# A change to a kernel

A Trainium2 kernel in Tile for eight cores. Each change is traced through the code before it is run; then its result is given, and at the end why.

## The reference

~~~python
import numpy as np
import jax
import jax.numpy as jnp
def _softmax(x, axis=-1):
    return jax.nn.softmax(x, axis=axis)
def _gelu(x):
    return jax.nn.gelu(x, approximate=True)
def _silu(x):
    return jax.nn.silu(x)
def _sigmoid(x):
    return jax.nn.sigmoid(x)
def _layernorm(x, axis=-1, eps=1e-05):
    m = jnp.mean(x, axis=axis, keepdims=True)
    v = jnp.var(x, axis=axis, keepdims=True)
    return (x - m) / jnp.sqrt(v + eps)
def _scatter_add(tgt, idx, src, axis=0):
    return tgt.at[idx].add(src)
def _segment_sum(src, seg, n):
    return jax.ops.segment_sum(src, seg, n)
kernel_name = 'mk_pixart_resid_d1_seqx_r4_2f8f26'
def setup_float32(seed: int=0):
    np.random.seed(seed)
    _w = jnp.asarray
    def _rec_inputs():
        import jax
        import jax.numpy as jnp
        _rk = jax.random.key(0)
        x = 7.22e-05 + 1 * jax.random.normal(jax.random.fold_in(_rk, 1), (2, 1024, 256), jnp.float32)
        _lenS = 1024 - jax.random.randint(jax.random.fold_in(_rk, 7), (2,), 0, max(1, 1024 // 4) + 1, jnp.int32)
        _lenS2 = 154 - jax.random.randint(jax.random.fold_in(_rk, 8), (2,), 0, max(1, 154 // 4) + 1, jnp.int32)
        _ctx_1024P = jax.random.normal(jax.random.fold_in(_rk, 11), (2, 16, 256), jnp.float32)
        _ctx_1024c = jax.random.dirichlet(jax.random.fold_in(_rk, 511), 0.3 * jnp.ones((16,), jnp.float32), (2, 154))
        _ctx_1024t = jnp.einsum('bsk,bkd->bsd', _ctx_1024c, _ctx_1024P)
        _ctx_1024t = _ctx_1024t * jax.lax.rsqrt(jnp.mean(jnp.square(_ctx_1024t)) + 1e-12) * 0.953939
        ctx_1024 = 4.13588e-05 + 0.999923 * (_ctx_1024t + 0.3 * jax.random.normal(jax.random.fold_in(_rk, 611), (2, 154, 256), jnp.float32))
        condB_tau = jax.random.uniform(jax.random.fold_in(_rk, 12), (2,), jnp.float32, 0.0, 1.45372)
        fside_BxS2_0 = 0.0088954 + 1.00633 * jax.random.normal(jax.random.fold_in(_rk, 13), (2, 154), jnp.float32)
        return (x, ctx_1024, condB_tau, fside_BxS2_0)
    x, ctx_1024, condB_tau, fside_BxS2_0 = _rec_inputs()
    def _L0_xcond_setup():
        import jax, jax.numpy as jnp
        import numpy as np
        D_MODEL = 256
        N_HEADS = 16
        key = jax.random.key(0)
        ks = jax.random.split(key, 16)
        B, L, S, D = (4, 512, 512, D_MODEL)
        inp = {'q': jax.random.normal(ks[0], (B, L, D), jnp.float32), 'k': jax.random.normal(ks[1], (B, S, D), jnp.float32), 'v': jax.random.normal(ks[2], (B, S, D), jnp.float32), 'tau': jax.random.uniform(ks[3], (B, 1), jnp.float32, 0.5, 1.5), 'delta': jax.random.normal(ks[4], (B, S), jnp.float32)}
        s = 1.0 / np.sqrt(D)
        inp['Wq'] = jax.random.normal(ks[5], (D, D), jnp.float32) * s
        inp['bq'] = jnp.zeros((D,), jnp.float32)
        inp['Wk'] = jax.random.normal(ks[6], (D, D), jnp.float32) * s
        inp['bk'] = jnp.zeros((D,), jnp.float32)
        inp['Wv'] = jax.random.normal(ks[7], (D, D), jnp.float32) * s
        inp['bv'] = jnp.zeros((D,), jnp.float32)
        inp['Wo'] = jax.random.normal(ks[8], (D, D), jnp.float32) * s
        inp['bo'] = jnp.zeros((D,), jnp.float32)
        return inp
    _L0_xcond_all = _L0_xcond_setup()
    _L0_xcond_in = {k: v for k, v in _L0_xcond_all.items() if k in ('Wq', 'bq', 'Wk', 'bk', 'Wv', 'bv', 'Wo', 'bo')}
    del _L0_xcond_all
    def _L0_ffn_setup():
        import jax, jax.numpy as jnp
        import numpy as np
        DIM = 256
        HIDDEN = 1024
        E = 8
        B, S = (2, 1024)
        key = jax.random.key(0)
        ks = jax.random.split(key, 8)
        sd = 1.0 / np.sqrt(DIM)
        sh = 1.0 / np.sqrt(HIDDEN)
        return {'x': jax.random.normal(ks[0], (B, S, DIM), dtype=jnp.float32), 'router_w': jax.random.uniform(ks[1], (DIM, E), jnp.float32, -sd, sd), 'router_b': jax.random.uniform(ks[2], (E,), jnp.float32, -sd, sd), 'w1': jax.random.uniform(ks[3], (E, DIM, 2 * HIDDEN), jnp.float32, -sd, sd), 'b1': jax.random.uniform(ks[4], (E, 2 * HIDDEN), jnp.float32, -sd, sd), 'w2': jax.random.uniform(ks[5], (E, HIDDEN, DIM), jnp.float32, -sh, sh), 'b2': jax.random.uniform(ks[6], (E, DIM), jnp.float32, -sh, sh)}
    _L0_ffn_all = _L0_ffn_setup()
    _L0_ffn_in = {k: v for k, v in _L0_ffn_all.items() if k in ('router_w', 'router_b', 'w1', 'b1', 'w2', 'b2')}
    del _L0_ffn_all
    return {'x': x, 'ctx_1024': ctx_1024, 'condB_tau': condB_tau, 'fside_BxS2_0': fside_BxS2_0, 'L0_xcond_Wq': _L0_xcond_in['Wq'], 'L0_xcond_bq': _L0_xcond_in['bq'], 'L0_xcond_Wk': _L0_xcond_in['Wk'], 'L0_xcond_bk': _L0_xcond_in['bk'], 'L0_xcond_Wv': _L0_xcond_in['Wv'], 'L0_xcond_bv': _L0_xcond_in['bv'], 'L0_xcond_Wo': _L0_xcond_in['Wo'], 'L0_xcond_bo': _L0_xcond_in['bo'], 'L0_ffn_router_w': _L0_ffn_in['router_w'], 'L0_ffn_router_b': _L0_ffn_in['router_b'], 'L0_ffn_w1': _L0_ffn_in['w1'], 'L0_ffn_b1': _L0_ffn_in['b1'], 'L0_ffn_w2': _L0_ffn_in['w2'], 'L0_ffn_b2': _L0_ffn_in['b2']}
def reference_float32(x, ctx_1024, condB_tau, fside_BxS2_0, L0_xcond_Wq, L0_xcond_bq, L0_xcond_Wk, L0_xcond_bk, L0_xcond_Wv, L0_xcond_bv, L0_xcond_Wo, L0_xcond_bo, L0_ffn_router_w, L0_ffn_router_b, L0_ffn_w1, L0_ffn_b1, L0_ffn_w2, L0_ffn_b2):
    import jax
    import jax.numpy as jnp
    def _L0_xcond_ref(q, k, v, tau, delta, Wq, bq, Wk, bk, Wv, bv, Wo, bo):
        import jax, jax.numpy as jnp
        import numpy as np
        D_MODEL = 256
        N_HEADS = 16
        B, L, D = q.shape
        S = k.shape[1]
        H = N_HEADS
        E = D // H
        qh = (q @ Wq.T + bq).reshape(B, L, H, E)
        kh = (k @ Wk.T + bk).reshape(B, S, H, E)
        vh = (v @ Wv.T + bv).reshape(B, S, H, E)
        scale = 1.0 / np.sqrt(E).astype(np.float32)
        scores = jnp.einsum('blhe,bshe->bhls', qh, kh)
        scores = scores * tau[:, None, None, :] + delta[:, None, None, :]
        a = jax.nn.softmax(scale * scores, axis=-1)
        out = jnp.einsum('bhls,bshd->blhd', a, vh).reshape(B, L, D)
        return out @ Wo.T + bo
    def _L0_ffn_ref(x, router_w, router_b, w1, b1, w2, b2):
        import jax, jax.numpy as jnp
        import numpy as np
        DIM = 256
        HIDDEN = 1024
        E = 8
        B, S = (2, 1024)
        logits = jnp.einsum('bsd,de->bse', x, router_w) + router_b
        probs = jax.nn.softmax(logits, axis=-1)
        top1 = jnp.argmax(probs, axis=-1)
        out = jnp.zeros_like(x)
        for i in range(E):
            h = jnp.einsum('bsd,df->bsf', x, w1[i]) + b1[i]
            a, g = jnp.split(h, 2, axis=-1)
            y = jnp.einsum('bsh,hd->bsd', a * jax.nn.sigmoid(g), w2[i]) + b2[i]
            out = out + jnp.where((top1 == i)[..., None], y, 0.0)
        return out
    x = x + _L0_xcond_ref(_layernorm(x, axis=-1), ctx_1024, ctx_1024, condB_tau[:, None], fside_BxS2_0, L0_xcond_Wq, L0_xcond_bq, L0_xcond_Wk, L0_xcond_bk, L0_xcond_Wv, L0_xcond_bv, L0_xcond_Wo, L0_xcond_bo)
    x = x + _L0_ffn_ref(_layernorm(x, axis=-1), L0_ffn_router_w, L0_ffn_router_b, L0_ffn_w1, L0_ffn_b1, L0_ffn_w2, L0_ffn_b2)
    return x
_drawn_inputs = setup_float32
def setup_float32(seed=0):
    import zlib
    import numpy as np
    out = dict(_drawn_inputs(seed))
    spreads = {'L0_xcond_bq': (0.0, 0.392),
     'L0_xcond_bk': (0.0, 0.8),
     'L0_xcond_bv': (0.0, 0.1),
     'L0_xcond_bo': (0.0, 0.1)}
    factors = {'L0_ffn_b1': 5.936, 'L0_ffn_b2': 3.541}
    for name, (base, spread) in spreads.items():
        noise = np.random.default_rng([zlib.crc32(name.encode()), seed]).standard_normal(out[name].shape)
        drawn = base * np.exp(spread * noise) if base else spread * noise
        out[name] = jnp.asarray(drawn.astype(out[name].dtype))
    for name, factor in factors.items():
        out[name] = (out[name] * factor).astype(out[name].dtype)
    return out
def setup_inputs():
    return {k: jnp.asarray(v).astype(jnp.bfloat16) for k, v in setup_float32(0).items()}
def reference(**inputs):
    out = reference_float32(**{k: v.astype(jnp.float32) for k, v in inputs.items()})
    return jax.tree.map(lambda v: v.astype(jnp.bfloat16), out)
~~~

## The kernel

This version passes the check below. Lines that stand in the diff are not repeated here, as marked.

~~~python
import numpy as np
from concourse import mybir
import concourse.bass as bass
BF = mybir.dt.bfloat16
F32 = mybir.dt.float32
I32 = mybir.dt.int32
U32 = mybir.dt.uint32
F16 = mybir.dt.float16
ALU = mybir.AluOpType
ACTF = mybir.ActivationFunctionType
AX = mybir.AxisListType
S = 154
# ... lines 13 to 19 stand in the diff
    nc = tc.nc
    out = outs[0]
    x = ins["x"]
    V, A, T, G = nc.vector, nc.scalar, nc.tensor, nc.gpsimd
    with tc.sbuf_pool(name="cst", bufs=1) as cp, tc.sbuf_pool(name="wts", bufs=1) as wp, \
            tc.sbuf_pool(name="wk", bufs=2) as kp, \
            tc.psum_pool(name="ps", bufs=2) as pp:
        def tile_c(shape, dt, name):
            return cp.tile(shape, dt, name=name)
        class Chain:
            def __init__(self):
                self.prev = None
            def __call__(self, *a, **k):
                i = T.matmul(*a, skip_group_check=True, **k)
                if self.prev is not None:
                    tc.add_manual_dep(i.ins, self.prev.ins.name,
                                      mybir.DependencyInfo(mybir.DependencyClass.NoSync,
# ... lines 37 to 43 stand in the diff
        G.affine_select(out=ident[:], in_=ident[:], compare_op=ALU.is_equal, fill=0.0, base=0,
# ... lines 45 to 63 stand in the diff
        wload(nc.scalar, "Wv")
        wload(nc.sync, "Wo")
        pidx = np.arange(128)
        cf = np.zeros((128, 32), np.float32)
        cf[:, 0] = 0.25 * (pidx % 32 < 16)
        cf[:, 1] = 0.25 * (pidx % 32 == 16) + 1.0 * (pidx % 32 == 17)
        for h in range(4):
            cf[:, 2 + h] = (pidx // 32 == h)
            cf[:, 6 + h] = (pidx // 32 == h) * (pidx % 32 < 26)
        cf[:, 10:18] = np.arange(8)[None, :]
        cf[:, 18] = 1e-5
        cf[:, 19] = (pidx % 32 == 16)
        cf[:, 20] = (pidx % 32 < 16)
# ... lines 77 to 89 stand in the diff
        rowload(2, "bv")
        rowload(3, "bo")
        nc.gpsimd.dma_start(out=rw_sb[:], in_=ins["L0_ffn_router_w"][:].rearrange("(k p) e -> p k e", p=128))
        nc.gpsimd.dma_start(out=rbrow[:], in_=ins["L0_ffn_router_b"][:].rearrange("(o e) -> o e", o=1))
        nc.gpsimd.dma_start(out=b1n[:], in_=ins["L0_ffn_b1"][:].rearrange("e (m c) -> (e m) c", c=128))
        nc.gpsimd.dma_start(out=b2_sb[:], in_=ins["L0_ffn_b2"][:])
        w1t, w2t = [], []
        for e in range(8):
            t1 = wp.tile([128, 2, 2048], BF, name=f"w1_{e}")
            t2 = wp.tile([128, 8, 256], BF, name=f"w2_{e}")
            w1v = ins["L0_ffn_w1"][e].rearrange("(k p) f -> p k f", p=128)
            w2v = ins["L0_ffn_w2"][e].rearrange("(k p) f -> p k f", p=128)
            n1 = 4 if e < 3 else 2
            fw = 4096 // n1
# ... lines 104 to 110 stand in the diff
            w1t.append(t1)
            w2t.append(t2)
        TWk = tile_c([128, 2, 16, 32], BF, "TWk")
# ... lines 114 to 138 stand in the diff
                        pattern=[[1, 128]], channel_multiplier=-1)
        iota = tile_c([128, 1024], F16, "iota")
        G.iota(iota[:], pattern=[[1, 1024]], base=0, channel_multiplier=0,
# ... lines 142 to 162 stand in the diff
                for j in range(2):
                    pe_T(ps[:, k, j * 128:(j + 1) * 128], wnat[nm][:, j, k * 128:(k + 1) * 128])
            return ps
        ctxT = tile_c([128, 2, 2, S], BF, "ctxT")
        ps = pp.tile([128, 2, 2, 256], BF, name="psT", tag="tp")
# ... lines 168 to 173 stand in the diff
            G.tensor_copy(ctxR4[:, k, :, :, 0:26],
                          ctxT[:, k, :, 128:154].unsqueeze(2).to_broadcast([128, 2, 4, 26]))
        ps = wtrans("Wk")
# ... lines 177 to 184 stand in the diff
        for b in range(2):
            for k in range(2):
                pe_T(ps[:, k, b * 128:(b + 1) * 128], xn[:, b, k * 128:(k + 1) * 128])
        V.tensor_copy(xnT[:], ps[:])
# ... lines 189 to 195 stand in the diff
                   ctxT[:, k], start=(k == 0), stop=False)
            ch(ps[:], krow[:].rearrange("p h e -> p (h e)")[:, t * 128:(t + 1) * 128], drow2[:],
               start=False, stop=True)
            A.copy(Kp[:, t], ps[:])
            G.tensor_tensor(Kr[:, :, t, :, 0:26],
                            Kp[:, t, :, 128:154].unsqueeze(2).to_broadcast([128, 2, 4, 26]),
                            hmask.unsqueeze(1).unsqueeze(3).to_broadcast([128, 2, 4, 26]), op=ALU.mult)
        for t in range(4):
            qps = pp.tile([128, 256], F32, name="psQ", tag="mm")
            ch = Chain()
            for k in range(2):
                ch(qps[:], TWq[:, k].rearrange("p h e -> p (h e)")[:, t * 128:(t + 1) * 128],
                   xnT[:, k, :], start=(k == 0), stop=False)
            ch(qps[:], qrow[:].rearrange("p h e -> p (h e)")[:, t * 128:(t + 1) * 128],
               trow[:].rearrange("p b n -> p (b n)"), start=False, stop=True)
            if t % 2 == 0:
                V.tensor_copy(Qa[:, t], qps[:])
            else:
                A.copy(Qa[:, t], qps[:])
        def score_mms(b, Q):
            psr = pp.tile([128, 4, 128], F32, name="psr", tag="mm")
            psm = [pp.tile([128, 4, 128], F32, name="psm", tag=f"sc{h}", bufs=1) for h in range(4)]
            for t in range(4):
                for h in range(4):
                    T.matmul(psm[h][:, t, :], Kp[h * 32:(h + 1) * 32, t, b, 0:128],
                             Q[h * 32:(h + 1) * 32, t, :],
                             start=True, stop=True, tile_position=(h * 32, 0))
            for t in range(4):
                T.matmul(psr[:, t, :], Kr[:, b, t].rearrange("p h s -> p (h s)"), Q[:, t, :],
                         start=True, stop=True)
            pm = kp.tile([128, 4, 4, 128], BF, name="pm")
            pr = kp.tile([128, 4, 128], BF, name="pr")
            for h in range(4):
                A.activation(pm[:, h], psm[h][:], ACTF.Exp)
            A.activation(pr[:], psr[:], ACTF.Exp)
            return pm, pr
        ps_b = [score_mms(b, Qa[:, :, b * 128:(b + 1) * 128]) for b in range(2)]
        Vr = tile_c([128, 2, 4, 4, 17], BF, "Vr")
        WvT = tile_c([128, 2, 256], BF, "WvT")
        WoT = tile_c([128, 2, 272], BF, "WoT")
        ps = wtrans("Wv")
        V.tensor_copy(WvT[:], ps[:])
# ... lines 238 to 244 stand in the diff
            for k in range(2):
                ch(ps[:, 256:512], ctxR4[:, k, b].rearrange("p h s -> p (h s)"), WvT[:, k],
                   start=(k == 0), stop=(k == 1))
            V.tensor_copy(Vp[:, b, :, 0:16], ps[:, 0:256].rearrange("p (h e) -> p h e", e=16))
            V.tensor_tensor(Vr[:, b, :, :, 0:16],
                            ps[:, 256:512].rearrange("p (t h e) -> p t h e", h=4, e=16),
# ... lines 251 to 257 stand in the diff
        ch(ps[:, 1], ones[0:1, 0:128], rbrow[:], start=False, stop=True)
        rwb = tile_c([128, 2, 8], F32, "rwb")
        V.tensor_copy(rwb[:], ps[:])
        rwf = tile_c([128, 2, 8], F32, "rwf")
        rwc = tile_c([128, 2, 2, 8], BF, "rwc")
        for k in range(2):
# ... lines 264 to 270 stand in the diff
                for i in range(2):
                    ch(ps[:, m], wnat["Wo"][:, j, m * 128:(m + 1) * 128], rwc[:, i, j],
                       start=(m == 0 and j == 0 and i == 0), stop=(j == 1 and i == 1))
        wrf = tile_c([128, 2, 8], F32, "wrf")
# ... lines 275 to 285 stand in the diff
        bcb = tile_c([128, 4, 128], BF, "bcb")
        G.tensor_copy(bcb[:], bcol[:].unsqueeze(2).to_broadcast([128, 4, 128]))
        xT = tile_c([128, 2, 256], BF, "xT")
        ps = pp.tile([128, 2, 256], BF, name="psT", tag="tp")
        for b in range(2):
            for k in range(2):
                pe_T(ps[:, k, b * 128:(b + 1) * 128], x_sb[:, b, k * 128:(k + 1) * 128])
        V.tensor_copy(xT[:], ps[:])
        ps = pp.tile([128, 128], BF, name="psT", tag="tp")
        pe_T(ps[:], b1n[:])
# ... lines 296 to 302 stand in the diff
        ix8 = tile_c([128, 2, 8], U32, "ix8")
        pos0 = tile_c([128, 2], F32, "pos0")
        iot8 = tile_c([128, 8], U32, "iot8")
        capo = tile_c([1, 2, 8], BF, "capo")
        V.tensor_copy(iot8[:], cst[:, 10:18])
        V.tensor_scalar(capo[:], cst[0:1, 10:18].unsqueeze(1).to_broadcast([1, 2, 8]), float(CAP), None, op0=ALU.mult)
        rs = tile_c([128, 2, 16], F32, "rsum")
        rk = tile_c([128, 2], F32, "rk")
        SelT = tile_c([128, 8, 2, 128], BF, "SelT")
        MhT = tile_c([8, 2, 128], BF, "MhT")
        ysl = tile_c([128, 8, 256], BF, "ysl")
        fin = tile_c([128, 2, 256], BF, "fin")
        def attend(b, pm, pr):
            po = pp.tile([128, 16, 17], F32, name="po", tag="mm")
            ch = Chain()
            for h in range(4):
                for t in range(4):
                    ch(po[:, 4 * t + h, :], pm[:, h, t, :], Vp[:, b, 4 * t + h, :],
                       start=(t == 0 and h == 0), stop=False)
            for t in range(4):
                ch(po[:, 4 * t:4 * t + 4, :].rearrange("p h e -> p (h e)"), pr[:, t, :],
                   Vr[:, b, t].rearrange("p h e -> p (h e)"), start=False, stop=(t == 3))
            V.reciprocal(rs[:, b], po[:, :, 16])
            on = kp.tile([128, 16, 16], BF, name="on")
            V.tensor_tensor(on[:], po[:, :, 0:16], rs[:, b].unsqueeze(2).to_broadcast([128, 16, 16]), op=ALU.mult)
            pt = pp.tile([128, 2, 128], BF, name="pt", tag="tp")
            for k in range(2):
                pe_T(pt[:, k], on[:].rearrange("p h e -> p (h e)")[:, k * 128:(k + 1) * 128])
            V.tensor_copy(OT[:, :, b * 128:(b + 1) * 128], pt[:])
            px = pp.tile([128, 264], F32, name="px", tag=f"sc{b}", bufs=1)
# ... lines 333 to 339 stand in the diff
                for i in range(2):
                    ch(lgc, xT[:, k, b * 128:(b + 1) * 128], rwc[:, i, k], start=False, stop=False)
                    ch(lgc, bcb[:, 2 + k], rwc[:, i, k], start=False, stop=False)
            for k in range(2):
                ch(px[:], OT[:, k, b * 128:(b + 1) * 128], WoT[:, k, 0:264], start=False, stop=False)
            for k in range(2):
                ch(lgc, OT[:, k, b * 128:(b + 1) * 128], WoT[:, k, 264:272], start=False, stop=(k == 1))
            st = kp.tile([128, 6], F32, name="st2")
            mv = kp.tile([128, 2], F32, name="mv2")
            rs2 = kp.tile([128, 1], F32, name="rs2")
            nmr = kp.tile([128, 1], F32, name="nmr")
            V.bn_stats(st[:], px[:, 0:256])
            V.bn_aggr(mv[:], st[:])
            A.activation(rs2[:], mv[:, 1:2], ACTF.Ln, bias=epsc[:])
            A.activation(rs2[:], rs2[:], ACTF.Exp, scale=-0.5)
            lg = kp.tile([128, 8], F32, name="lg")
            mx8 = kp.tile([128, 8], F32, name="mx8")
            V.scalar_tensor_tensor(lg[:], lgc, rs2[:], rwb[:, 1], op0=ALU.mult, op1=ALU.add)
            V.max(mx8[:], lg[:])
            V.max_index(ix8[:, b], mx8[:], lg[:])
# ... lines 360 to 366 stand in the diff
            ch(pk[:].rearrange("p b e -> p (b e)"), ones[0:1, 0:128], capo[:].rearrange("p b e -> p (b e)"),
               start=True, stop=False)
            ch(pk[:, 0], tri[:], Mh[:, 0], start=False, stop=True)
            ch(pk[:, 1], ones[:, 0:128], Mh[:, 0], start=False, stop=False)
            ch(pk[:, 1], tri[:], Mh[:, 1], start=False, stop=True)
            rt = kp.tile([128, 2, 8], F32, name="rt")
            for b in range(2):
                V.scalar_tensor_tensor(rt[:, b], pk[:, b], 0.0, Mh[:, b], op0=ALU.add, op1=ALU.mult,
                                       accum_out=pos0[:, b:b + 1])
        def rank_only():
            G.tensor_copy(ixf[:], ix8[:, :, 0])
            G.tensor_scalar(rk[:], ixf[:], -float(CAP), None, op0=ALU.mult)
            G.tensor_tensor(rk[:], rk[:], pos0[:], op=ALU.add)
        def dispatch(cap, pos):
            ns = 8 * cap
            NH = ns // 2
            Sel = kp.tile([128, 2, ns], BF, name=f"Sel{cap}", bufs=1)
            for c in range(2):
                for b in range(2):
                    V.tensor_scalar(Sel[:, b, c * NH:(c + 1) * NH], iota[:, c * NH:(c + 1) * NH], pos[:, b:b + 1],
                                    None, op0=ALU.is_equal)
# ... lines 388 to 394 stand in the diff
                    if m == 0:
                        V.tensor_copy(Xg[:, m, c * NH:(c + 1) * NH], pg[:])
                    else:
                        A.copy(Xg[:, m, c * NH:(c + 1) * NH], pg[:])
            return Sel, Xg
        def later_round(cap, r):
            pos = kp.tile([128, 2], F32, name="pos")
            neg = kp.tile([128, 2], F32, name="neg")
            if r:
                V.tensor_scalar(rk[:], rk[:], -float(cap), None, op0=ALU.add)
            V.tensor_scalar(neg[:], rk[:], 0.0, 8192.0, op0=ALU.is_lt, op1=ALU.mult)
            V.tensor_scalar(pos[:], rk[:], float(cap), 8192.0, op0=ALU.is_ge, op1=ALU.mult)
            V.tensor_tensor(pos[:], pos[:], rk[:], op=ALU.add)
            V.tensor_tensor(pos[:], pos[:], neg[:], op=ALU.add)
            V.scalar_tensor_tensor(pos[:], ixf[:], float(cap), pos[:], op0=ALU.mult, op1=ALU.add)
            return pos
        def slot_major(cap, Sel):
            for e2 in range(4):
                pt = pp.tile([128, 4, 128], BF, name="pst2", tag="tp")
                for i in range(2):
                    for b in range(2):
                        e = 2 * e2 + i
                        pe_T(pt[0:cap, 2 * i + b, :], Sel[:, b, e * cap:(e + 1) * cap])
                V.tensor_copy(SelT[0:cap, 2 * e2:2 * e2 + 2].rearrange("p e b n -> p (e b) n"), pt[0:cap])
            pt = pp.tile([8, 2, 128], BF, name="pst3", tag="tp")
            for b in range(2):
                pe_T(pt[:, b], Mh[:, b])
            V.tensor_copy(MhT[:], pt[:])
        def experts(cap, Sel, Xg, b2, last):
            fin_ps = pp.tile([128, 2, 256], F32, name="finps", bufs=1, tag="sc0")
            fch = Chain()
            for e in range(8):
                act = kp.tile([128, 8, cap], BF, name=f"act{cap}")
                for half in range(2):
                    pa = pp.tile([128, 4, cap], F32, name="pa", tag="mm")
                    pgt = pp.tile([128, 4, cap], F32, name="pgt", tag="tp")
                    for i in range(4):
                        m = half * 4 + i
                        for k in range(2):
                            T.matmul(pgt[:, i], w1t[e][:, k, 1024 + m * 128:1024 + (m + 1) * 128],
                                     Xg[:, k, e * cap:(e + 1) * cap], start=(k == 0), stop=(k == 1))
                        for k in range(2):
                            T.matmul(pa[:, i], w1t[e][:, k, m * 128:(m + 1) * 128],
                                     Xg[:, k, e * cap:(e + 1) * cap], start=(k == 0), stop=(k == 1))
                    sg = kp.tile([128, 4, cap], BF, name=f"sg{cap}")
                    for i in range(4):
                        m = half * 4 + i
                        A.activation(sg[:, i], pgt[:, i], ACTF.Sigmoid, bias=b1T[:, e, 8 + m:9 + m])
                    for i in range(4):
                        m = half * 4 + i
                        V.scalar_tensor_tensor(act[:, m], pa[:, i], b1T[:, e, m:m + 1], sg[:, i],
                                               op0=ALU.add, op1=ALU.mult)
                if e == 0:
                    slot_major(cap, Sel)
                py = pp.tile([128, 256], F32, name="py", tag=f"sc{1 + e % 2}", bufs=1)
                for m in range(8):
                    T.matmul(py[0:cap], act[:, m], w2t[e][:, m], start=(m == 0), stop=(m == 7))
                A.copy(ysl[0:cap, e], py[0:cap])
                for b in range(2):
                    fch(fin_ps[:, b], SelT[0:cap, e, b], ysl[0:cap, e], start=(e == 0 and b == 0),
                        stop=(not b2 and e == 7))
            if b2:
                for b in range(2):
                    fch(fin_ps[:, b], MhT[:, b], b2_sb[:], start=False, stop=(b == 1))
            for b in range(2):
                V.tensor_tensor(fin[:, b] if last else x1[:, b], fin_ps[:, b], x1[:, b], op=ALU.add)
        def exact_scores(b):
            Qf = kp.tile([128, 4, 128], BF, name="Qf", bufs=1)
            Mx = kp.tile([128, 16, 32], BF, name="Mxf", bufs=1)
            V.memset(Mx[:], 0.0)
            for t in range(4):
                s1 = [pp.tile([128, S], F32, name="s1", tag=f"sc{h}", bufs=1) for h in range(4)]
                for h in range(4):
                    T.matmul(s1[h][:], Qa[h * 32:(h + 1) * 32, t, b * 128:(b + 1) * 128],
                             Kp[h * 32:(h + 1) * 32, t, b, :],
                             start=True, stop=True, tile_position=(h * 32, 0))
                for h in range(4):
                    V.tensor_reduce(out=Mx[:, 4 * t + h, 17:18], in_=s1[h][:], axis=AX.X, op=ALU.max)
            pmx = pp.tile([128, 4, 128], BF, name="pmx", tag="tp")
            for t in range(4):
# ... lines 475 to 484 stand in the diff
        bad = tile_c([128, 4], F32, "bad")
        G.tensor_scalar(okm[:], rs[:].rearrange("p b h -> p (b h)"), 1e-20, None, op0=ALU.is_ge)
        G.tensor_scalar(okm2[:], rs[:].rearrange("p b h -> p (b h)"), 1e20, None, op0=ALU.is_le)
        G.tensor_tensor(okm[:], okm[:], okm2[:], op=ALU.mult)
        V.tensor_reduce(out=bad[:, 0:1], in_=okm[:], axis=AX.X, op=ALU.min)
        V.tensor_scalar(bad[:, 1:3], rk[:], float(CAP), None, op0=ALU.is_ge)
        badb = tile_c([128, 2], BF, "badb")
        V.tensor_scalar(badb[:, 0:1], bad[:, 0:1], -1.0, 1.0, op0=ALU.mult, op1=ALU.add)
        V.tensor_tensor(badb[:, 1:2], bad[:, 1:2], bad[:, 2:3], op=ALU.add)
        pfl = pp.tile([1, 2], F32, name="pfl", tag="mm")
        T.matmul(pfl[:], ones[:, 0:1], badb[:], start=True, stop=True)
        fli = tile_c([1, 1], I32, "fli")
        flf = tile_c([1, 1], F32, "flf")
        V.tensor_reduce(out=flf[:], in_=pfl[:], axis=AX.X, op=ALU.add)
        V.tensor_copy(fli[:], flf[:])
        flag = nc.values_load(fli[0:1, 0:1], min_val=0, max_val=1024)
# ... lines 501 to 507 stand in the diff
                pos = later_round(128, r)
                Sel, Xg = dispatch(128, pos)
                experts(128, Sel, Xg, r == 0, r == 1)
        every = tile_c([128, 2, 8, 256], BF, "every")
        with tc.collective(replica_groups=[list(range(8))], shared_outs=[every[:]], sems=2) as cc:
            for b in range(2):
                cc.remote_dma_broadcast_einops(every[:, b], fin[:, b], remote_sem=cc.sems[b],
                                               repeat="R p f -> S p R f")
            for b in range(2):
                cc.wait_inc(cc.sems[b], 16, acquire=[every[:, b]])
        for b in range(2):
            (nc.sync if b == 0 else nc.scalar).dma_start(
                out=out[b].rearrange("(r p) d -> p r d", p=128), in_=every[:, b])
~~~

## The check

Each version is built for the chip and then run in the instruction-level simulator with its race detector on. The run must end, and the outputs must be finite and agree with the reference within bounds. A version can fail by a data race, a semaphore race, a deadlock, NaN or inf, wrong values, a read of memory that it has not written, or a refusal by the build. The simulator fills memory that was never written with NaN and refuses most reads of bytes that still belong to an earlier tile. Tile gives a tile its slot at its first write; tiles of one tag take their slots in the order in which the code first writes them, while other ready work may be reordered; a deadlock over slots is found when the kernel is built.

## Change 1, to the kernel above

~~~diff
--- before.py
+++ after.py
@@ -13,7 +13,7 @@
 SP = 160
 CAP = 96
 NSLOT = 8 * CAP
-NWARM = 9
+NWARM = 7
 def input_shard_spec():
     return {"x": (None, ("core_a", "core_b", "hbm"), None)}
 def kernel(tc, ins, outs):
@@ -37,7 +37,7 @@
                                                            mybir.DependencyReason.DATA), reason="bank order")
                 self.prev = i
         A.preload_act_table_set("natural_log_exp_and_others")
-        ones = tile_c([128, 512], BF, "ones")
+        ones = tile_c([128, 128], BF, "ones")
         V.memset(ones[:], 1.0)
         ident = tile_c([128, 128], BF, "ident")
         G.memset(ident[:], 1.0)
@@ -45,19 +45,19 @@
                         pattern=[[-1, 128]], channel_multiplier=1)
         warm = pp.tile([128, 512], F32, name="warm", tag="sc3", bufs=1)
         for i in range(NWARM):
-            T.matmul(warm[:], ones[:, 0:128], ones[:], start=True, stop=True)
+            T.matmul(warm[:], ones[:], ones[:].unsqueeze(1).to_broadcast([128, 4, 128]), start=True, stop=True)
         x_sb = tile_c([128, 2, 256], BF, "x_sb")
         ctx_sb = tile_c([128, 2, 256], BF, "ctx_sb")
         ctxr_sb = tile_c([26, 2, 256], BF, "ctxr_sb")
         wnat = {nm: tile_c([128, 2, 256], BF, "n" + nm) for nm in ("Wk", "Wq", "Wv", "Wo")}
         def wload(q, nm):
             q.dma_start(out=wnat[nm][:], in_=ins["L0_xcond_" + nm][:].rearrange("(j p) d -> p j d", p=128))
-        taurow = tile_c([1, 2], BF, "taurow")
-        drow2 = tile_c([2, 2, S], BF, "drow2")
-        V.memset(drow2[:], 1.0)
+        taucol = tile_c([128, 2], BF, "taucol")
+        drow2 = tile_c([128, 2, S], BF, "drow2")
+        V.memset(drow2[:].rearrange("p b s -> p (b s)").bitcast(I32), 0x3F803F80)
         nc.sync.dma_start(out=x_sb[:], in_=x[:].rearrange("b p d -> p b d"))
         nc.scalar.dma_start(out=ctx_sb[:], in_=ins["ctx_1024"][:, 0:128, :].rearrange("b p d -> p b d"))
-        nc.scalar.dma_start(out=taurow[:], in_=ins["condB_tau"][:].rearrange("(o b) -> o b", o=1))
+        nc.scalar.dma_start(out=taucol[:], in_=ins["condB_tau"][:].rearrange("(o b) -> o b", o=1).to_broadcast([128, 2]))
         wload(nc.sync, "Wk")
         nc.sync.dma_start(out=ctxr_sb[:], in_=ins["ctx_1024"][:, 128:154, :].rearrange("b p d -> p b d"))
         wload(nc.scalar, "Wq")
@@ -77,13 +77,13 @@
         cst = tile_c([128, 32], F32, "cst")
         hmask = cst[:, 2:6]
         hones = cst[:, 6:10]
-        brow = tile_c([1, 4, 256], BF, "brow")
+        brow = tile_c([128, 4, 256], BF, "brow")
         rw_sb = tile_c([128, 2, 8], BF, "rw_sb")
         rbrow = tile_c([1, 8], BF, "rbrow")
         b1n = tile_c([128, 128], BF, "b1n")
         b2_sb = tile_c([8, 256], BF, "b2_sb")
         def rowload(i, nm):
-            nc.gpsimd.dma_start(out=brow[:, i, :], in_=ins["L0_xcond_" + nm][:].rearrange("(o d) -> o d", o=1))
+            nc.gpsimd.dma_start(out=brow[0:1, i, :], in_=ins["L0_xcond_" + nm][:].rearrange("(o d) -> o d", o=1))
         nc.gpsimd.dma_start(out=drow2[0:1], in_=ins["fside_BxS2_0"][:].rearrange("(o b) s -> o b s", o=1))
         rowload(0, "bq")
         nc.gpsimd.dma_start(out=cst[:], in_=nc.inline_tensor(cf, name="cst_table")[:])
@@ -104,7 +104,7 @@
             for c in range(n1):
                 k, f0 = (c * fw) // 2048, (c * fw) % 2048
                 nc.sync.dma_start(out=t1[:, k, f0:f0 + fw], in_=w1v[:, k, f0:f0 + fw])
-            n2 = 2 if e < 3 else 1
+            n2 = 2 if e < 3 else 4 if e == 7 else 1
             for c in range(n2):
                 k8 = 8 // n2
                 nc.sync.dma_start(out=t2[:, c * k8:(c + 1) * k8], in_=w2v[:, c * k8:(c + 1) * k8])
@@ -114,25 +114,44 @@
         TWq = tile_c([128, 2, 16, 32], BF, "TWq")
         ctxR4 = tile_c([128, 2, 2, 4, 32], BF, "ctxR4")
         Kr = tile_c([128, 2, 4, 4, 32], BF, "Kr")
-        qrow = tile_c([2, 16, 32], BF, "qrow")
-        krow = tile_c([2, 16, 32], BF, "krow")
-        trow = tile_c([2, 2, 128], BF, "trow")
+        qrow = tile_c([128, 16, 32], BF, "qrow")
+        krow = tile_c([128, 16, 32], BF, "krow")
+        trow = tile_c([128, 2, 128], BF, "trow")
+        e0 = tile_c([128, 128], BF, "e0")
         epsc = tile_c([128, 1], F32, "epsc")
         Vp = tile_c([128, 2, 16, 17], BF, "Vp")
+        x1 = tile_c([128, 2, 256], F32, "x1")
+        def zero(t, *dims):
+            V.memset(t[:].rearrange(*dims).bitcast(F32), 0.0)
         V.memset(epsc[:], 1e-5)
-        V.memset(TWk[:], 0.0)
-        V.memset(TWq[:], 0.0)
-        V.memset(krow[:], 0.0)
-        V.memset(krow[:, :, 17:18], -1.0)
+        zero(TWk, "p k h e -> p (k h e)")
+        zero(TWq, "p k h e -> p (k h e)")
+        st1 = tile_c([128, 2, 6], F32, "st1")
+        mv1 = tile_c([128, 2, 2], F32, "mv1")
+        rs1 = tile_c([128, 2], F32, "rs1")
+        for b in range(2):
+            V.bn_stats(st1[:, b], x_sb[:, b])
+            V.bn_aggr(mv1[:, b], st1[:, b])
+        A.activation(rs1[:], mv1[:, :, 1], ACTF.Ln, bias=epsc[:])
+        A.activation(rs1[:], rs1[:], ACTF.Exp, scale=-0.5)
+        V.scalar_tensor_tensor(rs1[:], rs1[:], 0.25, taucol[:], op0=ALU.mult, op1=ALU.mult)
+        zero(krow, "p h e -> p (h e)")
+        V.memset(krow[0:2, :, 17:18], -1.0)
         V.memset(krow[0:1, :, 17:18], 0.0)
         V.memset(krow[0:1, :, 16:17], 1.0)
-        V.memset(qrow[:], 0.0)
-        V.memset(qrow[:, :, 16:17], 1.0)
+        zero(qrow, "p h e -> p (h e)")
+        V.memset(qrow[0:2, :, 16:17], 1.0)
         V.memset(qrow[0:1, :, 16:17], 0.0)
-        V.memset(trow[:], 0.25)
-        V.memset(ctxR4[:], 0.0)
-        V.memset(Kr[:], 0.0)
+        V.memset(trow[:].rearrange("p b n -> p (b n)").bitcast(I32), 0x3E803E80)
+        V.tensor_scalar(trow[0:1], taucol[0:1].unsqueeze(2).to_broadcast([1, 2, 128]), 0.25, None, op0=ALU.mult)
+        A.activation(Kr[:].rearrange("p b t h s -> p (b t) (h s)"), ones[:].unsqueeze(1).to_broadcast([128, 8, 128]),
+                     ACTF.Copy, scale=0.0)
+        A.activation(ctxR4[:].rearrange("p k b h s -> p (k b) (h s)"),
+                     ones[:].unsqueeze(1).to_broadcast([128, 4, 128]), ACTF.Copy, scale=0.0)
+        zero(e0, "p n -> p n")
+        V.memset(e0[0:1], 1.0)
         V.memset(Vp[:, :, :, 16:17], 1.0)
+        V.memset(brow[:, 3, :].bitcast(F32), 0.0)
         tri = tile_c([128, 128], BF, "tri")
         G.memset(tri[:], 1.0)
         G.affine_select(out=tri[:], in_=tri[:], compare_op=ALU.is_gt, fill=0.0, base=0,
@@ -142,21 +161,6 @@
                allow_small_or_imprecise_dtypes=True)
         def pe_T(dst_ps, src, k_rows=128):
             T.transpose(dst_ps, src, ident[0:k_rows, 0:k_rows])
-        def layernorm(dst, src):
-            st = kp.tile([128, 2, 6], F32, name="st")
-            mv = kp.tile([128, 2, 2], F32, name="mv")
-            rs = kp.tile([128, 2], F32, name="rs")
-            for b in range(2):
-                V.bn_stats(st[:, b], src[:, b])
-                V.bn_aggr(mv[:, b], st[:, b])
-            A.activation(rs[:], mv[:, :, 1], ACTF.Ln, bias=epsc[:])
-            A.activation(rs[:], rs[:], ACTF.Exp, scale=-0.5)
-            V.tensor_scalar(trow[0:1], taurow[:].unsqueeze(2).to_broadcast([1, 2, 128]), 0.25, None, op0=ALU.mult)
-            pst = pp.tile([128, 2], F32, name="pst", tag="mm")
-            T.matmul(pst[:], ones[0:1, 0:128], trow[0:1, :, 0], start=True, stop=True)
-            V.tensor_tensor(rs[:], rs[:], pst[:], op=ALU.mult)
-            for b in range(2):
-                V.tensor_scalar(dst[:, b], src[:, b], mv[:, b, 0:1], rs[:, b:b + 1], op0=ALU.subtract, op1=ALU.mult)
         def wtrans(nm):
             ps = pp.tile([128, 2, 256], BF, name="psT", tag="tp")
             for k in range(2):
@@ -168,6 +172,8 @@
         for b in range(2):
             for k in range(2):
                 pe_T(ps[:, k, b, 0:128], ctx_sb[:, b, k * 128:(k + 1) * 128])
+        for b in range(2):
+            for k in range(2):
                 pe_T(ps[:, k, b, 128:154], ctxr_sb[:, b, k * 128:(k + 1) * 128], 26)
         A.copy(ctxT[:].rearrange("p k b s -> p (k b) s"), ps[:, :, :, 0:S].rearrange("p k b s -> p (k b) s"))
         for k in range(2):
@@ -177,8 +183,9 @@
         V.tensor_copy(TWk[:, :, :, 0:16], ps[:].rearrange("p k (h e) -> p k h e", e=16))
         xn = tile_c([128, 2, 256], BF, "xn")
         xnT = tile_c([128, 2, 256], BF, "xnT")
-        layernorm(xn, x_sb)
-        V.tensor_copy(qrow[0:1, :, 0:16], brow[:, 0, :].rearrange("o (h e) -> o h e", e=16))
+        for b in range(2):
+            V.tensor_scalar(xn[:, b], x_sb[:, b], mv1[:, b, 0:1], rs1[:, b:b + 1], op0=ALU.subtract, op1=ALU.mult)
+        V.tensor_copy(qrow[0:1, :, 0:16], brow[0:1, 0, :].rearrange("o (h e) -> o h e", e=16))
         ps = wtrans("Wq")
         V.tensor_copy(TWq[:, :, :, 0:16], ps[:].rearrange("p k (h e) -> p k h e", e=16))
         ps = pp.tile([128, 2, 256], BF, name="psT", tag="tp")
@@ -189,7 +196,7 @@
         Kp = tile_c([128, 4, 2, S], BF, "Kp")
         Qa = tile_c([128, 4, 256], BF, "Qa")
         for t in range(4):
-            ps = pp.tile([128, 2, S], F32, name="psK", tag="mm")
+            ps = pp.tile([128, 2, S], F32, name="psK", tag=f"sc{t}", bufs=1)
             ch = Chain()
             for k in range(2):
                 ch(ps[:], TWk[:, k].rearrange("p h e -> p (h e)")[:, t * 128:(t + 1) * 128],
@@ -238,7 +245,7 @@
         G.tensor_copy(Vr[:, :, :, :, 16].rearrange("p b t h -> p (b t) h"),
                       hones.unsqueeze(1).to_broadcast([128, 8, 4]))
         for b in range(2):
-            ps = pp.tile([128, 512], F32, name="psV", tag="mm")
+            ps = pp.tile([128, 512], F32, name="psV", tag="tp")
             ch = Chain()
             for k in range(2):
                 ch(ps[:, 0:256], ctxT[:, k, b, 0:128], WvT[:, k], start=(k == 0), stop=(k == 1))
@@ -251,7 +258,7 @@
                             hones.unsqueeze(1).unsqueeze(3).to_broadcast([128, 4, 4, 16]), op=ALU.mult)
         ps = wtrans("Wo")
         V.tensor_copy(WoT[:, :, 0:256], ps[:])
-        ps = pp.tile([128, 2, 8], F32, name="psrw", tag="mm")
+        ps = pp.tile([128, 2, 8], F32, name="psrw", tag="tp")
         ch = Chain()
         for k in range(2):
             ch(ps[:, 0], ones[:, 0:128], rw_sb[:, k], start=(k == 0), stop=(k == 1))
@@ -264,7 +271,7 @@
             V.scalar_tensor_tensor(rwf[:, k], rwb[:, 0], -1.0 / 256, rw_sb[:, k], op0=ALU.mult, op1=ALU.add)
         V.tensor_copy(rwc[:, 0], rwf[:])
         V.tensor_tensor(rwc[:, 1], rwf[:], rwc[:, 0], op=ALU.subtract)
-        ps = pp.tile([128, 2, 8], F32, name="pswr", tag="mm")
+        ps = pp.tile([128, 2, 8], F32, name="pswr", tag="tp")
         ch = Chain()
         for m in range(2):
             for j in range(2):
@@ -275,11 +282,11 @@
         V.tensor_copy(wrf[:], ps[:])
         V.tensor_copy(WoT[:, :, 256:264], wrf[:])
         V.tensor_tensor(WoT[:, :, 264:272], wrf[:], WoT[:, :, 256:264], op=ALU.subtract)
-        ps = pp.tile([128, 4], F32, name="psb", tag="mm")
+        ps = pp.tile([128, 4], F32, name="psb", tag="tp")
         ch = Chain()
         for i in range(2):
             for k in range(2):
-                ch(ps[:, 2 * i + k:2 * i + k + 1], brow[:, 2 + i, k * 128:(k + 1) * 128], ones[0:1, 0:1],
+                ch(ps[:, 2 * i + k:2 * i + k + 1], brow[0:1, 2 + i, k * 128:(k + 1) * 128], ones[0:1, 0:1],
                    start=(i == 0 and k == 0), stop=True)
         bcol = tile_c([128, 4], BF, "bcol")
         V.tensor_copy(bcol[:], ps[:])
@@ -296,7 +303,6 @@
         b1T = tile_c([128, 8, 16], F32, "b1T")
         V.tensor_copy(b1T[:].rearrange("p e m -> p (e m)"), ps[:])
         OT = tile_c([128, 2, 256], BF, "OT")
-        x1 = tile_c([128, 2, 256], F32, "x1")
         xn2b = tile_c([128, 2, 256], BF, "xn2b")
         ixf = tile_c([128, 2], F32, "ixf")
         Mh = tile_c([128, 2, 8], BF, "Mh")
@@ -333,7 +339,7 @@
             ch = Chain()
             lgc = px[:, 256:264]
             ch(px[:, 0:256], ident[:], x_sb[:, b], start=True, stop=False)
-            ch(px[:, 0:256], ones[0:1, 0:128], brow[:, 3, :], start=False, stop=False)
+            ch(px[:, 0:256], e0[:], brow[:, 3, :], start=False, stop=False)
             for k in range(2):
                 ch(px[:], bcb[:, k], WoT[:, k, 0:264], start=False, stop=False)
                 ch(lgc, bcb[:, k], WoT[:, k, 264:272], start=False, stop=False)
@@ -360,7 +366,7 @@
             V.tensor_tensor(Mh[:, b], iot8[:], ix8[:, b, 0:1].to_broadcast([128, 8]), op=ALU.is_equal)
             V.tensor_scalar(nmr[:], mv[:, 0:1], rs2[:], -1.0, op0=ALU.mult, op1=ALU.mult)
             A.activation(xn2b[:, b], px[:, 0:256], ACTF.Identity, scale=rs2[:], bias=nmr[:])
-            A.copy(x1[:, b], px[:, 0:256])
+            return px
         def ranks():
             pk = pp.tile([128, 2, 8], F32, name="pk", tag="mm")
             ch = Chain()
@@ -388,7 +394,7 @@
             Xg = kp.tile([128, 2, ns], BF, name=f"Xg{cap}", bufs=1)
             for c in range(2):
                 for m in range(2):
-                    pg = pp.tile([128, NH], F32, name="pg", tag="mm")
+                    pg = pp.tile([128, NH], F32, name="pg", **(dict(tag=f"sc{2 + m}", bufs=1) if c else dict(tag="mm")))
                     for b in range(2):
                         T.matmul(pg[:], xn2b[:, b, m * 128:(m + 1) * 128], Sel[:, b, c * NH:(c + 1) * NH],
                                  start=(b == 0), stop=(b == 1))
@@ -475,10 +481,11 @@
                 pe_T(pmx[:, t], Mx[:, 4 * t:4 * t + 4, :].rearrange("p h e -> p (h e)"))
             V.tensor_tensor(Qf[:], pmx[:], Qa[:, :, b * 128:(b + 1) * 128], op=ALU.add)
             return score_mms(b, Qf[:])
-        for b in range(2):
-            attend(b, *ps_b[b])
+        pxs = [attend(b, *ps_b[b]) for b in range(2)]
         ranks()
         Sel, Xg = dispatch(CAP, pos0)
+        for b in range(2):
+            V.tensor_copy(x1[:, b], pxs[b][:, 0:256])
         rank_only()
         okm = tile_c([128, 32], F32, "okm")
         okm2 = tile_c([128, 32], F32, "okm2")
@@ -501,7 +508,8 @@
         experts(CAP, Sel, Xg, True, True)
         with tc.If(flag > 0, preferred_fallthrough_block=False):
             for b in range(2):
-                attend(b, *exact_scores(b))
+                px = attend(b, *exact_scores(b))
+                V.tensor_copy(x1[:, b], px[:, 0:256])
             ranks()
             rank_only()
             for r in range(2):
~~~

### Trace

1. The diff in order.
   - `NWARM` goes from 9 to 7.
   - `ones` shrinks to [128,128], and the warm matmul (tag sc3) reads it broadcast to [128,4,128].
   - `taurow` becomes `taucol` [128,2]; `drow2` becomes 128 partitions, filled through an I32 view.
   - `brow` becomes [128,4,256]; `rowload` writes `brow[0:1, i, :]`.
   - `w2` of e=7 is loaded in 4 pieces.
   - `qrow`, `krow`, `trow` become 128 partitions; `e0` is new; `x1` moves up; memsets use 4-byte views; the layernorm statistics move up; ScalarE zeroes `Kr` and `ctxR4`; `brow[:, 3, :]` gets a memset.
   - The `layernorm` helper goes; the ctx transposes are reordered; `xn` uses `mv1` and `rs1`.
   - `psK` moves to sc0..sc3; `psV`, `psrw`, `pswr`, `psb` move to tp.
   - The bo matmul in `attend` uses `e0` and all 128 partitions of `brow[:, 3, :]`; `attend` returns px and the x1 copy follows `dispatch`.
   - `pg` for c=1 uses sc2 and sc3. The block under `If` copies x1 itself.

2. Is `ones` still wide enough? The printed column slices of `ones` are `ones[0:1, 0:128]`, `ones[:, 0:128]`, `ones[:, 0:1]` and `ones[0:1, 0:1]`, all inside 128 columns. The warm operand has 4*128 = 512 elements, equal to the output's 512 fp32, one 2 KiB bank. `warm` is read by nothing printed.

3. Are the I32 fills exact? 0x3F803F80 has two halves 0x3F80, bf16 1.0. It spans 30 bits with the lowest seven clear, so 23 significant bits, which fit fp32 exactly. 0x3E803E80 likewise gives 0.25 twice. `drow2` holds 2*154 = 308 bf16, 154 whole words; `trow` holds 256, 128 words. The zero fills cover 1024, 512, 128 and, for `brow[:, 3, :]`, 256 bf16, all even. Closed.

4. Do the 128-row contractions keep their sums? `krow` is zeroed, then rows 0:2 of column 17 get -1, row 0 column 17 gets 0 and row 0 column 16 gets 1. Rows 2..127 are zero and meet `drow2` rows of 1.0, adding 0. Row 0 meets the fside DMA, written after the `drow2` memset in program order. `qrow` rows 2..127 are zero against 0.25 in `trow`; row 1 gives column 16 the value 0.25; row 0 carries bq against 0.25*tau. The product equals the old two-row one. No row is unwritten.

5. Does the query scale survive? The old code multiplied the reciprocal deviation by `trow[0, b, 0]` = 0.25*tau broadcast through PE. The new line `V.scalar_tensor_tensor(rs1[:], rs1[:], 0.25, taucol[:], ...)` gives rs1*0.25*tau[b] per partition, and `taucol` is filled on all 128 partitions by the broadcast DMA. A source may repeat by the DMA page of the Trainium skill. `epsc` is set before the Ln reads it. Closed.

6. PSUM slots. Tags mm and tp have two buffers each and sc0..sc3 one each: 8 banks. `warm` takes sc3 first, then `psK` t=0..3 takes sc0..sc3 and each is released after `Kp` is made from it (`Kr` reads `Kp`, so only `A.copy` reads PSUM). `psm` follows on the same tags. `px` takes sc0 for b=0 and sc1 for b=1 and both stay live through `ranks` and `dispatch`. `dispatch` needs mm for c=0 and sc2, sc3 for c=1, neither held by `px`. The x1 copies then free sc0 and sc1, before `finps` asks for sc0 and `py` e=0 for sc1. In the `If` block, x1 is copied before the next `exact_scores` asks for sc0. No cycle. `psV` at 512 fp32 fills exactly one tp bank.

7. Who writes `brow[:, 3, :]`, and in which order? In program order: `rowload(3, "bo")` issues the gpsimd DMA to `brow[0:1, 3, :]`; this line stands before `rw_sb`, before the w1/w2 loop and before `TWk = tile_c(...)`. Afterwards, in the hunk that begins at `TWq`, comes `V.memset(brow[:, 3, :].bitcast(F32), 0.0)`. Its range is partitions 0..127, columns 0..255 of row 3, including partition 0, bytes the DMA just delivered.

8. Could the DMA land after the memset? Tile tracks write-after-write and makes the later traced instruction wait for the earlier. The memset is later, so it waits for the bo DMA and then zeroes its 512 bytes. No race, but bo is gone on every schedule. Is there a second load of bo? The hunk from 114 on is printed in full and has none, and no later printed line writes `brow`; the lines between the `Vp` memset and `tri` hold nothing else.

9. Who reads it then? `ch(px[:, 0:256], e0[:], brow[:, 3, :], ...)`: `e0` row 0 is 1.0, the rest 0, so every token should receive `brow[0, 3, :]`, now 0. Also `psb` with i=1 reads `brow[0:1, 3, k*128:...]`, so `bcol[:, 2:4]` and `bcb[:, 2+k]` are zero and the router correction for bo is dropped too. `px` therefore lacks bo consistently.

10. How large is that? `L0_xcond_bo` is drawn with spread 0.1, not zero, so every output element of the residual lacks a term of about 0.1 against values of order 1. The second layernorm's input shifts as well, so some tokens near a tie choose another expert, and those rows differ by whole expert outputs. All values remain finite.

11. Remaining places. The ScalarE zeroing of `Kr` and `ctxR4` uses finite `ones` times 0.0; later writes fill columns 0:26. `e==7` with n2=4 gives four pieces of two k blocks, covering eight. The ctx transposes only change order. None fails.

12. Weighing: the bo loss in steps 7 to 9 is certain on every schedule and stops neither build nor run. The bounds are not printed, so a loose bound is the one way through. The forecast is finite outputs that miss the output bias, along with some rerouted tokens.

Verdict before the run: it gives wrong values (chance of passing: 5 in 100).

### Result

The version gave wrong values.

~~~text
AssertionError: relative error 1.090937e-01 > 2e-2
assert 0.10909368984705872 < 0.02
~~~

## Trying a fix

Steps 7 to 9 found this: the late zero fill of `brow[:, 3, :]` erases bo. The relative error 1.090937e-01 against the bound 2e-2 fits a lost term of spread 0.1 beside values of order 1. The fill must precede `rowload(3, "bo")`.

~~~diff
--- before.py
+++ after.py
@@ -79,4 +79,5 @@
         hones = cst[:, 6:10]
         brow = tile_c([128, 4, 256], BF, "brow")
+        V.memset(brow[:, 3, :].bitcast(F32), 0.0)
         rw_sb = tile_c([128, 2, 8], BF, "rw_sb")
         rbrow = tile_c([1, 8], BF, "rbrow")
@@ -152,5 +153,4 @@
         V.memset(e0[0:1], 1.0)
         V.memset(Vp[:, :, :, 16:17], 1.0)
-        V.memset(brow[:, 3, :].bitcast(F32), 0.0)
         tri = tile_c([128, 128], BF, "tri")
         G.memset(tri[:], 1.0)
~~~

The fill now comes before the DMA in program order, so Tile makes the DMA wait and row 0 ends as bo, while partitions 1 to 127 stay zero for the `e0` matmul. `drow2` already uses this order. No tile or PSUM slot is added, and the new wait has no cycle because the fill has no input. The remaining risk is a second numerical fault hidden under the error of 0.109. Chance of passing: 93 in 100.

The patched version passed the check.

The pass confirms that bo was the only term missing beyond the bound; how much rerouted tokens added to the error stays unmeasured, and the patched version was not run on a chip. The patch cures the fault and gives up no part of the change: the one order between fill and load is turned round, so the bo load now waits for the fill. No other printed fill needs mending.

## Why change 1 failed

The rule that decides is program order, kept by Tile's dependency tracking: of two overlapping writes the later one stands, and no race is reported. Before the change `brow` had one partition and no memset, and the bo matmul contracted that partition alone, so nothing had to be cleared. A chip would be harmed as well, since the same order clears the same bytes; not run.

The trace in hindsight. Steps 7 to 9 decided it, and they hold. The result settles the doubt in step 12 about the unprinted bounds: the error is more than five times the bound. Step 10's estimate of the size fits, though the rerouted tokens it expects are not visible in the message. The pass of the patched version bears out steps 2 to 6 and 11 as far as this check reaches, since no second fault showed once bo was kept.

To carry over. When a buffer loaded by DMA is widened to more partitions and a memset is added to clear the new ones, check that the memset stands before the load in program order or leaves out the loaded partition; Tile's ordering makes the later write win, without a race report.
